# A change to a kernel

A Trainium2 kernel in raw Bass. Each change is traced through the code before it is run; then its result is given, and at the end why.

## The inputs

From the reference program:

~~~python
kernel_name = 'mk_xattn_ffn_d4_seqx_r8_1b00a1'
~~~

The reference program's inputs, by name, type and shape:

~~~text
x: float32 [32, 56, 128]
ctx_1024: float32 [32, 1500, 128]
mask_BxS2_ik0: int32 [32, 1500]
mask_BxS2_bk0: bool [32, 1500]
L0_xattn_Wq: float32 [128, 128]
L0_xattn_bq: float32 [128]
L0_xattn_Wk: float32 [128, 128]
L0_xattn_bk: float32 [128]
L0_ffn_gate_w: float32 [8, 128]
L0_ffn_gate_b: float32 [8]
L0_ffn_w1: float32 [8, 512, 128]
L0_ffn_b1: float32 [8, 512]
L0_ffn_w2: float32 [8, 128, 512]
L0_ffn_b2: float32 [8, 128]
L1_xattn_Wq: float32 [128, 128]
L1_xattn_bq: float32 [128]
L1_xattn_Wk: float32 [128, 128]
L1_xattn_bk: float32 [128]
L1_xattn_Wv: float32 [128, 128]
L1_xattn_bv: float32 [128]
L1_xattn_Wo: float32 [128, 128]
L1_xattn_bo: float32 [128]
L1_ffn_gate_w: float32 [128, 8]
L1_ffn_gate_b: float32 [8]
L1_ffn_w1: float32 [8, 128, 512]
L1_ffn_b1: float32 [8, 512]
L1_ffn_w2: float32 [8, 512, 128]
L1_ffn_b2: float32 [8, 128]
L2_xattn_w_q: float32 [128, 128]
L2_xattn_w_k: float32 [128, 128]
L2_xattn_w_v: float32 [128, 128]
L2_xattn_w_o: float32 [128, 128]
L2_ffn_w1: float32 [128, 512]
L2_ffn_b1: float32 [512]
L2_ffn_w2: float32 [512, 128]
L2_ffn_b2: float32 [128]
L3_xattn_ln_x_w: float32 [128]
L3_xattn_ln_x_b: float32 [128]
L3_xattn_ln_l_w: float32 [128]
L3_xattn_ln_l_b: float32 [128]
L3_xattn_Wq: float32 [128, 512]
L3_xattn_Wkv: float32 [128, 1024]
L3_xattn_q_scale: float32 [64]
L3_xattn_k_scale: float32 [64]
L3_xattn_Wo: float32 [512, 128]
L3_xattn_ln_o_w: float32 [128]
L3_xattn_ln_o_b: float32 [128]
L3_ffn_gate_w: float32 [2, 128]
L3_ffn_w1: float32 [2, 128, 512]
L3_ffn_b1: float32 [2, 512]
L3_ffn_w2: float32 [2, 512, 128]
L3_ffn_b2: float32 [2, 128]
L3_ffn_sw1: float32 [128, 512]
L3_ffn_sb1: float32 [512]
L3_ffn_sw2: float32 [512, 128]
L3_ffn_sb2: float32 [128]
~~~

## The kernel

This version passes the check below. Parts that the changes do not touch are left out, as marked.

~~~python
from contextlib import ExitStack
import concourse.bass as bass
from concourse import mybir
F32 = mybir.dt.float32
F32R = mybir.dt.float32r
I32 = mybir.dt.int32
ALU = mybir.AluOpType
ACT = mybir.ActivationFunctionType
AX = mybir.AxisListType
B, SQ, D = 32, 56, 128
SK = 1500
KT = 12
KP = SK // KT
TOK = B * SQ
NCH = 4
CH = TOK // NCH
NKC = 3
KC = SK // NKC
E, HID = 8, 512
HT = HID // D
TT = TOK // D
H16, DK = 16, 8
# ... lines 23 to 25 left out
HQ = H16 * SQ
RW = 2 * SQ
RT = HQ // RW
# ... lines 29 to 37 left out
def bcast(ap, n, at):
    shape = list(ap.shape)
    return ap.unsqueeze(at).broadcast_to(shape[:at] + [n] + shape[at:])
# ... lines 41 to 102 left out
        def bank(c):
            return s.ps[:, c, 0:len(tiles[c]) * D]
# ... lines 105 to 178 left out
def attention_one_head(nc, s, a, norm):
    PAIRS, NB = B // 2, 4
    QP = 64
    TG = KT // NKC
    with ExitStack() as ctx:
        def sb(name, shape, dt=F32):
            return ctx.enter_context(nc.sbuf_tensor(f"a0_{name}", shape, dt))
        sems = []
        def sem(name):
            sems.append(ctx.enter_context(nc.semaphore(f"a0_{name}")))
            return sems[-1]
        wq, wk, bias = sb("wq", [D, D]), sb("wk", [D, D]), sb("bias", [D, 2])
# ... lines 191 to 193 left out
        ctx_T = [sb(f"ctx_T{n}", [D, KT, KP]) for n in range(NB)]
        chunk_max, row_max, shift = sb("chunk_max", [D, NKC]), sb("row_max", [D, 1]), sb("shift", [D, 1])
        probs = sb("probs", [D, SK])
        chunk_sum, row_sum, inv = sb("chunk_sum", [D, NKC]), sb("row_sum", [D, 1]), sb("inv", [D, 1])
# ... lines 198 to 204 left out
        scores_made, chunk_maxed, maxed, shift_made, probs_made, summed, inverted = (
            sem(n) for n in ("scores_made", "chunk_maxed", "maxed", "shift_made", "probs_made", "summed", "inverted"))
# ... lines 207 to 211 left out
        def load_N(sp, b):
            keys = a["ctx_N"][b].rearrange("(p t) d -> p t d", t=KT)
# ... lines 214 to 243 left out
        def _(pe):
# ... lines 245 to 257 left out
            def scores(j):
                for u in range(2):
                    b = 2 * j + u
                    pe.wait_ge(T_loaded[b % NB], 16 * (b // NB) + 16)
                if j == 0:
                    pe.wait_ge(qbk_taken, 1)
                    pe.wait_ge(qk_taken, NCH)
                for k in range(NKC):
                    if j:
                        pe.wait_ge(probs_made, (j - 1) * NKC + k + 1)
                    for u in range(2):
                        b = 2 * j + u
                        mm = nc.tensor.matmul(s.ps[QP * u:QP * u + QP, k, 0:KC], qk_pad[:, b, :],
                                              ctx_T[b % NB][:, k * TG:(k + 1) * TG, :].rearrange("d t p -> d (t p)"),
                                              start=True, stop=True)
                    mm.then_inc(scores_made, 1)
# ... lines 274 to 283 left out
            def mix(j):
# ... lines 285 to 289 left out
                for t in range(KT):
                    if t % TG == 0:
                        pe.wait_ge(turned_taken, j * NKC + t // TG + 1)
                    for u in range(2):
                        mm = nc.tensor.matmul(s.ps[QP * u:QP * u + QP, 6, 0:D], probs_T[:, t, QP * u:QP * u + QP],
                                              ctx_N[(2 * j + u) % NB][:, t, :], start=(t == 0), stop=(t == KT - 1),
                                              skip_group_check=True)
# ... lines 297 to 332 left out
        def _(dve):
# ... lines 334 to 369 left out
            def add(j):
                dve.wait_ge(out_turned, j + 1)
                cols = s.x_T[:, j * 2 * SQ:(j + 1) * 2 * SQ].rearrange("d (u q) -> d u q", u=2)
# ... lines 373 to 385 left out
def mixture(nc, s, a, layer, norm, top2):
    with ExitStack() as ctx:
        def sb(name, shape, dt=F32):
            return ctx.enter_context(nc.sbuf_tensor(f"{layer}f_{name}", shape, dt))
        sems = []
        def sem(name):
            sems.append(ctx.enter_context(nc.semaphore(f"{layer}f_{name}")))
            return sems[-1]
# ... lines 394 to 419 left out
        with nc.Block() as block:
# ... lines 421 to 449 left out
            def _(dve):
# ... lines 451 to 456 left out
                for e in range(E):
                    ins = nc.vector.tensor_copy(b1_blocks[:, e, :, e], b1[:, e, :])
# ... lines 459 to 471 left out
                if top2:
                    nc.vector.tensor_tensor(best[:, :, :], logits[:, :, :], bcast(row_max[:, :], E, 2), ALU.subtract)\
                        .then_inc(exps_made, 1)
                    chain(nc.vector.scalar_tensor_tensor(logits[:, :, :], won[:, :, :], -1e38, logits[:, :, :],
                                                         ALU.mult, ALU.add))
# ... lines 477 to 479 left out
                    chain(nc.vector.tensor_tensor(won[:, :, :], won[:, :, :], best[:, :, :], ALU.mult))
                    chain(nc.vector.tensor_reduce(row_max[:, :], won[:, :, :], AX.X, ALU.add))
                    chain(nc.vector.reciprocal(row_max[:, :], row_max[:, :]))
                    chain(nc.vector.tensor_tensor(won[:, :, :], won[:, :, :], bcast(row_max[:, :], E, 2), ALU.mult))
# ... lines 484 to 491 left out
                chain(nc.vector.tensor_tensor(weight_lo[:, :], weight_T[:, :], weight_hi[:, :].bitcast(F32), ALU.subtract))
        hidden_made, hidden_taken, out_made, out_taken, spread_made, spread_taken = (
            sem(n) for n in ("hidden_made", "hidden_taken", "out_made", "out_taken", "spread_made", "spread_taken"))
        start_at_one(nc, [spread_taken, hidden_taken, out_taken, out_made])
        NT = E * HT
        with nc.Block() as block:
# ... lines 498 to 532 left out
            def _(act):
                with act.Fori(0, NCH) as c:
                    for e in range(E):
# ... lines 536 to 540 left out
                        nc.scalar.activation(spread[:, e % 2, :], s.ps[:, 5 + e % 2, 0:CH], ACT.Copy)\
                            .then_inc(spread_taken, 1)
            @block.vector
            def _(dve):
                with dve.Fori(0, NCH) as c:
                    for n in range(NT):
# ... lines 547 to 553 left out
                        nc.vector.scalar_tensor_tensor(hidden[:, n % 4, :], s.ps[:, n % 4, 0:CH],
                                                       neg_b1[:, e, n % HT:n % HT + 1], spread[:, e % 2, :],
                                                       ALU.max, ALU.mult).then_inc(hidden_taken, 1)
                    dve.wait_ge(out_made, 1 + c * NT + NT)
                    nc.vector.tensor_tensor(s.x_T[:, bass.ds(c * CH, CH)], s.x_T[:, bass.ds(c * CH, CH)],
                                            s.ps[:, 4, 0:CH], ALU.add).then_inc(out_taken, 1)
        clear(nc, sems)
def attention_16_heads(nc, s, a, layer, masked, biased):
    G, HPG = 4, 4
    GR, GC4 = HPG * DK, HPG * SQ
# ... lines 564 to 611 stand in the diff
        sems = []
        def sem(name):
            sems.append(ctx.enter_context(nc.semaphore(f"{layer}a_{name}")))
            return sems[-1]
        wk, wv = sb("wk", [D, D]), sb("wv", [D, D])
        wo_quad = sb("wo_quad", [D, 4, D])
        bias, bias_q, bias_k = sb("bias", [D, 1]), sb("bias_q", [D, 1]), sb("bias_k", [D, 1])
# ... lines 619 to 625 stand in the diff
            valid_dram = nc.dram_tensor(f"{layer}_valid", [B, SK], F32, kind="Internal").ap()
        prep_loaded, zeroed, cut, prep, q_split, terms_moved, masks_made, masks_stored = (
            sem(n) for n in ("prep_loaded", "zeroed", "cut", "prep", "q_split", "terms_moved", "masks_made",
                             "masks_stored"))
        with ExitStack() as early:
            wq = sb("wq", [D, D], on=early)
            q, q_hi, q_lo = sb("q", [D, TOK], on=early), sb("q_hi", [D, TOK], F32R, early), sb("q_lo", [D, TOK], F32R, early)
            if masked:
                mask_i = sb("mask_i", [B, SK], I32, early)
                neg_all, valid_all = sb("neg_all", [B, 2, SK], F32R, early), sb("valid_all", [B, SK], on=early)
            with nc.Block() as block:
                @block.gpsimd
                def _(pool):
# ... lines 639 to 641 left out
                    nc.gpsimd.memset(bias_q[:, :], 0.0).then_inc(zeroed, 1)
                    nc.gpsimd.memset(bias_k[:, :], 0.0).then_inc(zeroed, 1)
                    nc.gpsimd.memset(head_mask[:, :], 1.0).then_inc(zeroed, 1)
                    pool.wait_ge(zeroed, 6)
                    nc.gpsimd.affine_select(out=head_mask[:, :], in_=head_mask[:, :], compare_op=ALU.is_ge, fill=0.0,
                                            base=0, pattern=[[-DK, H16]], channel_multiplier=1).then_inc(cut, 1)
                    pool.wait_ge(cut, 1)
                    nc.gpsimd.affine_select(out=head_mask[:, :], in_=head_mask[:, :], compare_op=ALU.is_ge, fill=0.0,
# ... lines 650 to 656 stand in the diff
                    nc.vector.tensor_copy(sum_rows[:, :, :], bcast(s.ident[:, DK:D:32], 32, 2)).then_inc(prep, 1)
                @block.sync
                def _(sp):
                    n = 3
                    for w, name in ((wq, "WqT"), (wk, "WkT"), (wv, "WvT")):
                        sp.dma_start(w[:, :], a[f"{layer}_{name}"]).then_inc(prep_loaded, 16)
                    if masked:
                        sp.dma_start(mask_i[:, :], a["mask_T"]).then_inc(prep_loaded, 16)
                        n += 1
                    sp.wait_ge(zeroed, 6)
                    for j in range(4):
                        sp.dma_start(wo_quad[32 * j:32 * j + DK, :, :], a[f"{layer}_WoT"][j]).then_inc(prep_loaded, 16)
                        n += 1
                        if biased:
                            sp.dma_start(bv_quad[32 * j:32 * j + DK, :], a[f"{layer}_bv"][j]).then_inc(prep_loaded, 16)
                            n += 1
                    if biased:
                        for column, name in ((bias, "bo"), (bias_q, "bq"), (bias_k, "bk")):
                            sp.dma_start(column[:, :], a[f"{layer}_{name}"]).then_inc(prep_loaded, 16)
                            n += 1
                    sp.wait_ge(prep_loaded, 16 * n)
            project(nc, s, [(q, wq[:, :], s.xn, bias_q[:, 0:1], float(DK) ** -0.5)])
            with nc.Block() as block:
                @block.scalar
                def _(act):
                    nc.scalar.activation(q_hi[:, :], q[:, :], ACT.Copy).then_inc(q_split, 1)
                @block.vector
                def _(dve):
                    if masked:
                        nc.vector.tensor_scalar(valid_all[:, :], mask_i[:, :], 0.0, None, ALU.not_equal)\
                            .then_inc(masks_made, 1)
                        for k, part in enumerate(MASKED_PARTS):
                            nc.vector.tensor_scalar(neg_all[:, k, :], mask_i[:, :], 0.0, part, ALU.is_equal, ALU.mult)\
                                .then_inc(masks_made, 1)
                    dve.wait_ge(q_split, 1)
                    nc.vector.tensor_tensor(q_lo[:, :], q[:, :], q_hi[:, :].bitcast(F32), ALU.subtract).then_inc(q_split, 1)
                @block.sync
                def _(sp):
                    if masked:
                        sp.wait_ge(masks_made, 3)
                        sp.dma_start(valid_dram, valid_all[:, :]).then_inc(masks_stored, 16)
# ... lines 698 to 942 stand in the diff
                    take_keys(item)
                elif item[0] == "values":
                    take_values(item)
            def take_acc(b):
# ... lines 947 to 1030 stand in the diff
def output_projection(nc, s, name, heads_out, wo_quad, bv_quad, bias):
    with ExitStack() as ctx:
        biased, product_made, added = (ctx.enter_context(nc.semaphore(f"{name}_{n}"))
                                       for n in ("biased", "product_made", "added"))
        blocks = ExitStack()
        block = blocks.enter_context(nc.Block())
        @block.tensor
        def _(pe):
            for c in range(NCH):
                pe.wait_ge(biased, c + 1)
                for g in range(4):
                    mm = nc.tensor.matmul(s.ps[:, c, 0:CH], wo_quad[:, g, :], heads_out[:, g, c * CH:(c + 1) * CH],
# ... lines 1043 to 1045 left out
        def _(pool):
            for c in range(NCH):
                cols = heads_out[:, :, c * CH:(c + 1) * CH]
                nc.gpsimd.tensor_tensor(cols, cols, bcast(bv_quad[:, :], CH, 2), ALU.add).then_inc(biased, 1)
# ... lines 1050 to 1057 left out
def quantized(nc, s, a):
    with ExitStack() as ctx:
        def sb(name, shape, dt=F32):
            return ctx.enter_context(nc.sbuf_tensor(f"q2_{name}", shape, dt))
        def sem(name):
            return ctx.enter_context(nc.semaphore(f"q2_{name}"))
# ... lines 1064 to 1069 left out
        ready, hidden_made, scaled, step, cells, ends, sloped, out_made = (
            sem(n) for n in ("ready", "hidden_made", "scaled", "step", "cells", "ends", "sloped", "out_made"))
        start_at_one(nc, [scaled, step, out_made])
        STEPS = 12
        block = ctx.enter_context(nc.Block())
# ... lines 1075 to 1099 left out
        def _(pool):
            with pool.Fori(0, NCH) as c:
                pool.wait_ge(ends, c * 2 + 2)
                nc.gpsimd.tensor_tensor(y1[:, :, :], y1[:, :, :], y0[:, :, :], ALU.subtract).then_inc(sloped, 1)
                pool.wait_ge(sloped, c * 2 + 1)
                pool.wait_ge(step, 1 + c * STEPS + 5)
                nc.gpsimd.tensor_tensor(y1[:, :, :], y1[:, :, :], clamped[:, :, :], ALU.mult).then_inc(sloped, 1)
        @block.vector
        def _(dve):
            nc.vector.memset(quarter[:, :], 0.25).then_inc(ready, 1)
            nc.vector.tensor_scalar(b1[:, :], b1[:, :], 256.0, None, ALU.mult).then_inc(ready, 1)
            nc.vector.tensor_scalar(b2[:, :], b2[:, :], 256.0, None, ALU.mult).then_inc(ready, 1)
            with dve.Fori(0, NCH) as c:
                count = [0]
                def chain(ins):
                    count[0] += 1
                    ins.then_inc(step, 1)
# ... lines 1117 to 1136 left out
def routed(nc, s, a):
    NE = 3
    with ExitStack() as ctx:
        def sb(name, shape, dt=F32):
            return ctx.enter_context(nc.sbuf_tensor(f"r3_{name}", shape, dt))
        def sem(name):
            return ctx.enter_context(nc.semaphore(f"r3_{name}"))
# ... lines 1144 to 1220 left out
def attention_latents(nc, s, a):
    with ExitStack() as ctx:
        def sb(name, shape, dt=F32):
            return ctx.enter_context(nc.sbuf_tensor(f"l3_{name}", shape, dt))
        def sem(name):
            return ctx.enter_context(nc.semaphore(f"l3_{name}"))
        NP = 4
# ... lines 1228 to 1230 left out
        wq, wk, wkT, wv = sb("wq", [D, HID]), sb("wk", [D, HID]), sb("wkT", [D, NP, D]), sb("wv", [D, HID])
# ... lines 1232 to 1240 left out
        with ExitStack() as sub:
            def tmp(name, shape, dt=F32):
                return sub.enter_context(nc.sbuf_tensor(f"l3_{name}", shape, dt))
# ... lines 1244 to 1247 left out
            inv = tmp("q_inv", [H8, CH])
# ... lines 1249 to 1251 left out
            made, step, q_made, squared, norms_made, std, spread_made = (
                sub.enter_context(nc.semaphore(f"l3q_{n}")) for n in
                ("made", "step", "q_made", "squared", "norms_made", "std", "spread_made"))
            with nc.Block() as block:
# ... lines 1256 to 1303 left out
                def _(dve):
# ... lines 1305 to 1308 left out
                    for c in range(NCH):
# ... lines 1310 to 1317 left out
                        for j in range(NP):
                            dve.wait_ge(spread_made, 4 * c + j + 1)
                            cols = q[:, j, c * CH:(c + 1) * CH]
# ... lines 1321 to 1352 left out
        G = sb("G", [D, HQ3])
# ... lines 1354 to 1360 left out
        inv, mixed, mixed_lat = sb("inv", [D, NP * SQ]), sb("mixed", [D, HQ3]), sb("mixed_lat", [D, HQ3])
        heads = sb("heads", [D, NP, SQ])
        loaded = [sem("even_loaded"), sem("odd_loaded")]
# ... lines 1364 to 1375 left out
        def rows(t):
# ... lines 1377 to 1516 left out
            def scores(b, u, more, between):
                for t in range(T):
                    if more and t == T - 1:
                        latents_may_turn(b + 1)
                    score_product(b, u, t)
                    if t in between:
                        between[t]()
                    if more and t >= T - 1 - NG:
                        turn_context(b + 1, 1 - u, t - (T - 1 - NG))
# ... lines 1526 to 1690 left out
            def scores(b, u, between):
                for t in range(T):
                    scale_scores(b, u, t)
                    if t >= 2:
                        raise_top(b, t - 1)
                    if t in between:
                        between[t]()
                raise_top(b, KT)
            def maxima(b):
                dve.wait_ge(top_turned, b + 1)
                nc.vector.tensor_reduce(neg_max[:, :], s.ps[0:2 * SQ, 4, 0:NP * KP].rearrange("p (j k) -> p j k", j=NP),
                                        AX.X, ALU.max, negate=True).then_inc(maxed, 1)
                dve.wait_ge(maxed, b + 1)
                nc.vector.tensor_tensor(diag[:, :, :], bcast(s.ident[0:2 * SQ, 0:2 * SQ], NP, 1),
                                        bcast(neg_max[:, :], 2 * SQ, 2), ALU.mult).then_inc(diag_made, 1)
# ... lines 1706 to 1777 left out
def build(nc, a, out_T):
    with ExitStack() as ctx:
        def sb(name, shape, dt=F32):
            return ctx.enter_context(nc.sbuf_tensor(name, shape, dt))
        def sem(name):
            return ctx.enter_context(nc.semaphore(name))
        s = Shared()
        s.ps = ctx.enter_context(nc.psum_tensor("ps", [D, 8, 512], F32))
        s.x_T, s.xn, s.ident, s.ones = sb("x_T", [D, TOK]), sb("xn", [D, TOK]), sb("ident", [D, D]), sb("ones", [D, D])
        s.average, s.eps = sb("average", [D, D]), sb("eps", [D, 1])
        s.means_made, s.centred, s.squared, s.vars_made, s.std_made, s.inverted, s.spread_made, s.scaled = (
            sem(n) for n in ("means_made", "centred", "squared", "vars_made", "std_made", "inverted", "spread_made",
                             "scaled"))
# ... lines 1791 to 1872 left out
~~~

## The check

Each version is built for the chip and then run in the instruction-level simulator with its race detector on. The run must end, and the outputs must be finite and agree with the reference within bounds. A version can fail by a data race, a semaphore race, a deadlock, NaN or inf, wrong values, a read of memory that it has not written, or a refusal by the build. The simulator fills memory that was never written with NaN and refuses most reads of bytes that still belong to an earlier tile.

## Change 1, to the kernel above

~~~diff
--- before.py
+++ after.py
@@ -564,48 +564,49 @@
     KQ = 3 * GR
     SHIFT = KQ + (2 if masked else 0)
     KS = SHIFT + 2
-    KT2 = KT // 2
-    HALF = SK // 2
-    NQ, NPR, GT = 3, 6, 3
-    NV, NK, ROWS = 3, NKC, RT * NKC
-    ND = NK + ROWS
-    NL = 2 if masked else 1
-    PIECES = 4 if masked else 3
-    row_slots = [2, 2, 2, 2, 3, 3, 3, 3, 2, 2, 0, 0]
-    key_slots = {0: 0, 4: 1, 6: 2}
-    value_slots = {2: 0, 5: 1, 8: 2}
-    step_items, first_row = [], 0
-    for t in range(KT):
-        rows = [("rows", 1, n) for n in range(first_row, first_row + row_slots[t])]
-        first_row += row_slots[t]
-        rows[1:1] = ([("keys", 2, key_slots[t])] if t in key_slots else []) + \
-            ([("values", 1, value_slots[t])] if t in value_slots else [])
-        step_items.append(rows)
-    scratch = [("keys", 0, n) for n in range(NK)] + [("keys", 1, n) for n in range(NK)]
-    scratch += [("values", 0, n) for n in range(NV)] + [("rows", 0, n) for n in range(ROWS)]
-    prologue = list(scratch)
+    NQ, NKB, NPR, GT = 3, 3, 6, 3
+    PAIRS, SINGLES = RT, RT // 2
+    ROWS = PAIRS + SINGLES
+    PIECES = 13 if masked else 12
+    before_scores = [("rows", 1, 0), ("keys", 2, 0), ("rows", 1, 1)]
+    step_items = [[("rows", 1, n)] for n in range(2, ROWS)] + [[], []]
+    step_items[2].append(("values", 1, 0))
+    step_items[3].append(("keys", 2, 1))
+    step_items[4].append(("sums", -1, 0))
+    step_items[5].append(("values", 1, 1))
+    step_items[11].append(("turn", 1, 0))
+    def of_batch(b, items):
+        return [(kind, b + ahead, n) for kind, ahead, n in items if 0 <= b + ahead < B]
+    prologue = [("keys", b, n) for b in range(2) for n in range(2)] + [("values", 0, n) for n in range(2)]
+    prologue += [("rows", 0, n) for n in range(ROWS)] + [("turn", 0, 0)]
+    scratch = list(prologue)
     for b in range(B):
-        scratch += [(kind, b + ahead, n) for t in range(KT) for kind, ahead, n in step_items[t] if b + ahead < B]
+        scratch += of_batch(b, before_scores)
+        for t in range(KT):
+            scratch += of_batch(b, step_items[t])
+    scratch += [("sums", B - 1, 0)]
     place = {item: k for k, item in enumerate(scratch)}
+    made = {item: k + 1 for k, item in enumerate(scratch)}
     by_dve, by_act = {}, {}
     for item in scratch:
         if item[0] == "values":
             by_act[item] = len(by_act) + 1
         else:
             by_dve[item] = len(by_dve) + 1
-    made = {item: k + 1 for k, item in enumerate(scratch)}
     def bank(item):
-        return 4 + place[item] % 2
-    def wait_for_bank(pe, item):
+        return 4 + place[item] % 2 * 2
+    def wait_for_banks(pe, item):
         k = place[item]
         if k >= 2 and scratch[k - 2] in by_act:
             pe.wait_ge(scratch_act, by_act[scratch[k - 2]])
         elif k >= 2:
             pe.wait_ge(scratch_dve, by_dve[scratch[k - 2]])
-    def row_of(n):
-        return n % RT, n // RT
-    def in_step(b, t):
-        return [(kind, b + ahead, n) for kind, ahead, n in step_items[t] if b + ahead < B]
+    def halves_of_row(n):
+        if n < PAIRS:
+            return [(n, 0), (n, 1)]
+        return [(2 * (n - PAIRS), 2), (2 * (n - PAIRS) + 1, 2)]
+    def key_cols(n):
+        return slice(0, 2 * KC) if n == 0 else slice(2 * KC, SK)
     with ExitStack() as ctx:
         def sb(name, shape, dt=F32, on=ctx):
             return on.enter_context(nc.sbuf_tensor(f"{layer}a_{name}", shape, dt))
@@ -619,7 +620,7 @@
         bv_quad = sb("bv_quad", [D, 4])
         head_mask, group_mask = sb("head_mask", [D, H16]), sb("group_mask", [D, HPG])
         sum_rows = sb("sum_rows", [D, 4, 32])
-        q_terms = sb("q_terms", [KQ, G, TOK], F32R)
+        q_dram = nc.dram_tensor(f"{layer}_q", [3, D, TOK], F32, kind="Internal").ap()
         valid = s.xn
         if masked:
             neg_dram = nc.dram_tensor(f"{layer}_neg", [B, 2, SK], F32, kind="Internal").ap()
@@ -650,7 +651,7 @@
                                             base=DK - 1, pattern=[[DK, H16]], channel_multiplier=-1).then_inc(cut, 1)
                 @block.vector
                 def _(dve):
-                    nc.vector.memset(s.ps[:, 6, 0:4 * SQ], 0.0).then_inc(prep, 1)
+                    nc.vector.memset(s.ps[:, 3, 0:4 * SQ], 0.0).then_inc(prep, 1)
                     dve.wait_ge(cut, 2)
                     nc.vector.tensor_reduce(group_mask[:, :], head_mask[:, :].rearrange("p (g h) -> p h g", h=HPG), AX.X,
                                             ALU.add).then_inc(prep, 1)
@@ -698,245 +699,243 @@
                         sp.dma_start(neg_dram, neg_all[:, :, :].bitcast(F32)).then_inc(masks_stored, 16)
                     sp.wait_ge(q_split, 2)
                     for k, part in enumerate((q_hi, q_hi, q_lo)):
-                        for g in range(G):
-                            sp.dma_start(q_terms[k * GR:(k + 1) * GR, g, :].bitcast(F32),
-                                         part[g * GR:(g + 1) * GR, :].bitcast(F32)).then_inc(terms_moved, 16)
-                    sp.wait_ge(terms_moved, 16 * 3 * G)
+                        sp.dma_start(q_dram[k], part[:, :].bitcast(F32)).then_inc(terms_moved, 16)
+                    sp.wait_ge(terms_moved, 48)
                     if masked:
                         sp.wait_ge(masks_stored, 32)
         heads_out = sb("heads_out", [D, 4, TOK])
         ctx_T = [sb(f"ctx_T{u}", [D, KT, KP]) for u in range(2)]
-        k_full = [sb(f"k_full{n}", [D, KC]) for n in range(2)]
+        k_full = sb("k_full", [D, SK])
         k_hi, k_lo = sb("k_hi", [D, SK], F32R), sb("k_lo", [D, SK], F32R)
-        keys = [sb(f"keys{u}", [KS, G, SK], F32R) for u in range(2)]
+        keys = [sb(f"keys{n}", [KS, G, SK], F32R) for n in range(NKB)]
+        q_terms = [sb(f"q_terms{u}", [KQ, G, SQ]) for u in range(2)]
         queries = [sb(f"queries{n}", [KS, G, GC4], F32R) for n in range(NQ)]
         v = [sb(f"v{u}", [KP, KT, H16, DK + 1]) for u in range(2)]
-        chunk_max = sb("chunk_max", [RW, RT, NKC])
+        chunk_max = sb("chunk_max", [RW, RT, 2])
         max_col = sb("max_col", [RW, RT])
         max_hi, max_lo = sb("max_hi", [RT, 2, RW], F32R), sb("max_lo", [RT, 2, RW], F32R)
         probs = [sb(f"probs{n}", [KP, HQ]) for n in range(NPR)]
         acc, inv = sb("acc", [D, 4 * SQ]), sb("inv", [D, 4 * SQ])
         ones_set, products, scratch_dve, scratch_act = (
             sem(n) for n in ("ones_set", "products", "scratch_dve", "scratch_act"))
-        ctx_loaded, valid_loaded = [sem("even_loaded"), sem("odd_loaded")], sem("valid_loaded")
-        first_half = [sem(f"first_half{g}") for g in range(G)]
-        second_half = [sem(f"second_half{g}") for g in range(G)]
-        k_hi_made, k_lo_made, queries_made, max_made, max_turned, max_split, row_moved, scores_made = (
-            sem(n) for n in ("k_hi_made", "k_lo_made", "queries_made", "max_made", "max_turned", "max_split",
-                             "row_moved", "scores_made"))
-        probs_made, probs_used, acc_taken, sums_made, inverted, normed = (
-            sem(n) for n in ("probs_made", "probs_used", "acc_taken", "sums_made", "inverted", "normed"))
+        ctx_loaded, terms_loaded = [[sem(f"{what}_loaded{u}") for u in range(2)] for what in ("ctx", "terms")]
+        valid_loaded, keys_moved = sem("valid_loaded"), sem("keys_moved")
+        k_hi_made, k_lo_made, queries_made, max_made, hi_split, row_moved, scores_made = (
+            sem(n) for n in ("k_hi_made", "k_lo_made", "queries_made", "max_made", "hi_split", "row_moved", "scores_made"))
+        probs_made, probs_used, acc_taken, normed = (
+            sem(n) for n in ("probs_made", "probs_used", "acc_taken", "normed"))
         batches = ExitStack()
         block = batches.enter_context(nc.Block())
         @block.sync
         def _(sp):
             def load_context(b):
                 if b >= 2:
-                    sp.wait_ge(products, made[("values", b - 2, NV - 1)])
+                    sp.wait_ge(products, made[("values", b - 2, 1)])
                 sp.dma_start(ctx_T[b % 2][:, :, :], a["ctx_T"][b].rearrange("d (t p) -> d t p", t=KT))\
                     .then_inc(ctx_loaded[b % 2], 16)
             def load_valid(b):
                 if b:
-                    sp.wait_ge(scratch_dve, by_dve[("keys", b - 1, NK - 1)])
-                sp.dma_start(valid[:, 0:SK], a_valid[b:b + 1].broadcast_to([D, SK])).then_inc(valid_loaded, 16)
-            def move_keys(b, half):
-                cols = slice(half * HALF, (half + 1) * HALF)
-                landed = second_half if half else first_half
+                    sp.wait_ge(scratch_dve, by_dve[("keys", b - 1, 1)])
+                sp.dma_start(valid[:, 0:SK], valid_dram[b:b + 1].broadcast_to([D, SK])).then_inc(valid_loaded, 16)
+            def load_terms(b):
                 if b >= 2:
-                    sp.wait_ge(scores_made, (b - 2) * KT + (half + 1) * KT2)
-                sp.wait_ge(k_lo_made, b * NK + (NK if half else 2))
+                    sp.wait_ge(queries_made, (b - 1) * G)
+                for k in range(3):
+                    sp.dma_start(q_terms[b % 2][k * GR:(k + 1) * GR, :, :],
+                                 q_dram[k, :, b * SQ:(b + 1) * SQ].rearrange("(g r) q -> r g q", g=G))\
+                        .then_inc(terms_loaded[b % 2], 16)
+            def move_keys(b):
+                if b >= NKB:
+                    sp.wait_ge(scores_made, (b - NKB + 1) * KT * 2)
                 if b == 0:
-                    sp.wait_ge(ones_set, 2 + NQ)
+                    sp.wait_ge(ones_set, NKB + NQ)
+                if masked:
+                    sp.dma_start(keys[b % NKB][KQ:KQ + 2, :, :].bitcast(F32), bcast(neg_dram[b], G, 1))\
+                        .then_inc(keys_moved, 16)
+                sp.wait_ge(k_lo_made, b * 2 + 2)
                 for g in range(G):
                     for k, part in enumerate((k_hi, k_lo, k_hi)):
-                        sp.dma_start(keys[b % 2][k * GR:(k + 1) * GR, g, cols].bitcast(F32),
-                                     part[g * GR:(g + 1) * GR, cols].bitcast(F32)).then_inc(landed[g], 16)
-                    if masked:
-                        sp.dma_start(keys[b % 2][KQ:KQ + 2, g, cols].bitcast(F32), neg_dram[b, :, cols]).then_inc(landed[g], 16)
+                        sp.dma_start(keys[b % NKB][k * GR:(k + 1) * GR, g, :].bitcast(F32),
+                                     part[g * GR:(g + 1) * GR, :].bitcast(F32)).then_inc(keys_moved, 16)
             def move_maxima(b):
-                sp.wait_ge(max_split, b * 2 + 2)
+                sp.wait_ge(scratch_dve, by_dve[("turn", b, 0)])
                 if b >= NQ:
-                    sp.wait_ge(scores_made, (b - NQ) * KT + KT)
+                    sp.wait_ge(scores_made, (b - NQ + 1) * KT * 2)
                 for k, part in enumerate((max_hi, max_lo)):
                     sp.dma_start(queries[b % NQ][SHIFT + k:SHIFT + k + 1, :, :].bitcast(F32), part[:, b % 2, :].bitcast(F32))\
                         .then_inc(row_moved, 16)
             if masked:
-                a_valid = valid_dram
                 load_valid(0)
             load_context(0)
+            load_terms(0)
+            load_terms(1)
             load_context(1)
-            move_keys(0, 0)
-            move_keys(0, 1)
+            move_keys(0)
             if masked:
                 load_valid(1)
-            move_keys(1, 0)
+            move_keys(1)
             if masked:
                 load_valid(2)
+            load_terms(2)
             load_context(2)
             move_maxima(0)
             for b in range(B):
-                if b + 1 < B:
-                    move_keys(b + 1, 1)
                 if b + 2 < B:
-                    move_keys(b + 2, 0)
+                    move_keys(b + 2)
                 if b + 3 < B:
                     load_context(b + 3)
                     if masked:
                         load_valid(b + 3)
+                    load_terms(b + 3)
                 if b + 1 < B:
                     move_maxima(b + 1)
         @block.gpsimd
         def _(pool):
             def take_keys_lo(b, n):
-                cols = slice(n * KC, (n + 1) * KC)
-                pool.wait_ge(k_hi_made, b * NK + n + 1)
-                nc.gpsimd.tensor_tensor(k_lo[:, cols], k_full[(b * NK + n) % 2][:, :], k_hi[:, cols].bitcast(F32), ALU.subtract)\
+                cols = key_cols(n)
+                pool.wait_ge(k_hi_made, b * 2 + n + 1)
+                nc.gpsimd.tensor_tensor(k_lo[:, cols], k_full[:, cols], k_hi[:, cols].bitcast(F32), ALU.subtract)\
                     .then_inc(k_lo_made, 1)
-                pool.wait_ge(k_lo_made, b * NK + n + 1)
+                pool.wait_ge(k_lo_made, b * 2 + n + 1)
             def spread_queries(b):
+                pool.wait_ge(terms_loaded[b % 2], 48 * (b // 2) + 48)
                 if b >= NQ:
-                    pool.wait_ge(scores_made, (b - NQ) * KT + KT)
+                    pool.wait_ge(scores_made, (b - NQ + 1) * KT * 2)
                 for g in range(G):
                     nc.gpsimd.tensor_tensor(queries[b % NQ][0:KQ, g, :].rearrange("p (h q) -> p h q", h=HPG),
-                                            bcast(q_terms[:, g, b * SQ:(b + 1) * SQ].bitcast(F32), HPG, 1),
+                                            bcast(q_terms[b % 2][:, g, :], HPG, 1),
                                             bcast(group_mask[0:KQ, :], SQ, 2), ALU.mult).then_inc(queries_made, 1)
                 pool.wait_ge(queries_made, b * G + G)
-            for u in range(2):
-                nc.gpsimd.memset(keys[u][KQ:KS, :, :].bitcast(F32), 1.0).then_inc(ones_set, 1)
+            for n in range(NKB):
+                nc.gpsimd.memset(keys[n][KQ:KS, :, :].bitcast(F32), 1.0).then_inc(ones_set, 1)
             for n in range(NQ):
                 nc.gpsimd.memset(queries[n][KQ:KS, :, :].bitcast(F32), 1.0).then_inc(ones_set, 1)
-            pool.wait_ge(ones_set, 2 + NQ)
+            pool.wait_ge(ones_set, NKB + NQ)
             for u in range(2):
                 nc.gpsimd.memset(v[u][:, :, :, DK:DK + 1], 1.0).then_inc(ones_set, 1)
-            pool.wait_ge(ones_set, 4 + NQ)
-            spread_queries(0)
-            for n in range(NK):
-                take_keys_lo(0, n)
-            spread_queries(1)
-            for n in range(NK):
-                take_keys_lo(1, n)
-            for b in range(B - 2):
-                spread_queries(b + 2)
-                for n in range(NK):
-                    take_keys_lo(b + 2, n)
+            pool.wait_ge(ones_set, NKB + NQ + 2)
+            for b in range(B):
+                spread_queries(b)
+                for n in range(2):
+                    take_keys_lo(b, n)
         @block.tensor
         def _(pe):
             def keys_product(item):
                 kind, b, n = item
                 if n == 0:
                     pe.wait_ge(ctx_loaded[b % 2], b // 2 * 16 + 16)
-                wait_for_bank(pe, item)
-                nc.tensor.matmul(s.ps[:, bank(item), 0:KC], wk[:, :],
-                                 ctx_T[b % 2][:, :, :].rearrange("d t p -> d (t p)")[:, n * KC:(n + 1) * KC],
-                                 start=True, stop=True).then_inc(products, 1)
+                wait_for_banks(pe, item)
+                for k in ((0, 1), (2,))[n]:
+                    mm = nc.tensor.matmul(s.ps[:, bank(item) + k % 2, 0:KC], wk[:, :],
+                                          ctx_T[b % 2][:, :, :].rearrange("d t p -> d (t p)")[:, k * KC:(k + 1) * KC],
+                                          start=True, stop=True)
+                mm.then_inc(products, 1)
             def values_product(item):
                 kind, b, n = item
-                wait_for_bank(pe, item)
-                for t in range(4):
-                    mm = nc.tensor.matmul(s.ps[0:KP, bank(item), t * D:(t + 1) * D], ctx_T[b % 2][:, 4 * n + t, :],
-                                          wv[:, :], start=True, stop=True, skip_group_check=True)
+                wait_for_banks(pe, item)
+                for t in (range(8), range(8, KT))[n]:
+                    mm = nc.tensor.matmul(s.ps[0:KP, bank(item) + t // 4 % 2, t % 4 * D:(t % 4 + 1) * D],
+                                          ctx_T[b % 2][:, t, :], wv[:, :], start=True, stop=True, skip_group_check=True)
                 mm.then_inc(products, 1)
             def score_rows(item):
                 kind, b, n = item
-                r, k = row_of(n)
-                g = r // 2
                 if n == 0:
                     pe.wait_ge(queries_made, b * G + G)
-                if k == 0 and r % 2 == 0:
-                    pe.wait_ge(first_half[g], (b + 1) * 16 * PIECES)
-                elif k == 1 and r % 2 == 0:
-                    pe.wait_ge(second_half[g], (b + 1) * 16 * PIECES)
-                wait_for_bank(pe, item)
-                nc.tensor.matmul(s.ps[0:RW, bank(item), 0:KC], queries[b % NQ][0:SHIFT, g, r % 2 * RW:(r % 2 + 1) * RW],
-                                 keys[b % 2][0:SHIFT, g, k * KC:(k + 1) * KC], start=True, stop=True).then_inc(products, 1)
+                    pe.wait_ge(keys_moved, (b + 1) * 16 * PIECES)
+                wait_for_banks(pe, item)
+                for half, (r, k) in enumerate(halves_of_row(n)):
+                    mm = nc.tensor.matmul(s.ps[0:RW, bank(item) + half, 0:KC],
+                                          queries[b % NQ][0:SHIFT, r // 2, r % 2 * RW:(r % 2 + 1) * RW],
+                                          keys[b % NKB][0:SHIFT, r // 2, k * KC:(k + 1) * KC], start=True, stop=True)
+                mm.then_inc(products, 1)
+            def turn(item):
+                kind, b, n = item
+                wait_for_banks(pe, item)
+                pe.wait_ge(max_made, b + 1)
+                nc.tensor.transpose(s.ps[0:RT, bank(item), 0:RW], max_col[:, :], s.ident[0:RW, 0:RW]).then_inc(products, 1)
+            def spread_sums(item):
+                kind, b, n = item
+                wait_for_banks(pe, item)
+                pe.wait_ge(acc_taken, b + 1)
+                nc.tensor.matmul(s.ps[:, bank(item), 0:4 * SQ], sum_rows[:, :, :].rearrange("p j i -> p (j i)"),
+                                 acc[:, :], start=True, stop=True).then_inc(products, 1)
             def make(item):
                 if item[0] == "keys":
                     keys_product(item)
                 elif item[0] == "values":
                     values_product(item)
+                elif item[0] == "rows":
+                    score_rows(item)
+                elif item[0] == "turn":
+                    turn(item)
                 else:
-                    score_rows(item)
-            def turn(b):
-                pe.wait_ge(max_made, b + 1)
-                if b >= 3:
-                    pe.wait_ge(normed, b - 2)
-                nc.tensor.transpose(s.ps[0:RT, 7, 0:RW], max_col[:, :], s.ident[0:RW, 0:RW]).then_inc(max_turned, 1)
-            def scores(b, t):
-                if t == 0:
+                    spread_sums(item)
+            def scores(b, t, h):
+                i = (b * KT + t) * 2 + h
+                if t == 0 and h == 0:
                     pe.wait_ge(row_moved, b * 32 + 32)
-                if b * KT + t >= 2:
-                    pe.wait_ge(probs_made, b * KT + t - 1)
-                for g in range(G):
-                    mm = nc.tensor.matmul(s.ps[0:KP, 2 * (t % 2) + g // 2, g % 2 * GC4:(g % 2 + 1) * GC4],
-                                          keys[b % 2][:, g, t * KP:(t + 1) * KP], queries[b % NQ][:, g, :],
+                if i >= 3:
+                    pe.wait_ge(probs_made, i - 2)
+                for g in (2 * h, 2 * h + 1):
+                    mm = nc.tensor.matmul(s.ps[0:KP, i % 3, g % 2 * GC4:(g % 2 + 1) * GC4],
+                                          keys[b % NKB][:, g, t * KP:(t + 1) * KP], queries[b % NQ][:, g, :],
                                           start=True, stop=True, skip_group_check=True)
                 mm.then_inc(scores_made, 1)
             def values(b, t):
-                pe.wait_ge(probs_made, b * KT + t + 1)
+                pe.wait_ge(probs_made, (b * KT + t) * 2 + 2)
                 if t == 0 and b:
                     pe.wait_ge(acc_taken, b)
-                if t % 4 == 0:
-                    pe.wait_ge(scratch_act, by_act[("values", b, t // 4)])
+                if t % 8 == 0:
+                    pe.wait_ge(scratch_act, by_act[("values", b, t // 8)])
                 if b == 0 and t == 0:
-                    pe.wait_ge(ones_set, 4 + NQ)
+                    pe.wait_ge(ones_set, NKB + NQ + 2)
                 for h in range(H16):
                     j, c = h % 4, h // 4
-                    mm = nc.tensor.matmul(s.ps[32 * j:32 * j + DK + 1, 6, c * SQ:(c + 1) * SQ], v[b % 2][:, t, h, :],
+                    mm = nc.tensor.matmul(s.ps[32 * j:32 * j + DK + 1, 3, c * SQ:(c + 1) * SQ], v[b % 2][:, t, h, :],
                                           probs[t % NPR][:, h * SQ:(h + 1) * SQ], start=(t == 0 and c == 0),
                                           stop=(t == KT - 1), skip_group_check=True)
                 mm.then_inc(probs_used, 1)
-            def spread_sums(b):
-                pe.wait_ge(acc_taken, b + 1)
-                if b:
-                    pe.wait_ge(normed, b)
-                nc.tensor.matmul(s.ps[:, 7, 256:256 + 4 * SQ], sum_rows[:, :, :].rearrange("p j i -> p (j i)"),
-                                 acc[:, :], start=True, stop=True, skip_group_check=True).then_inc(sums_made, 1)
             for item in prologue:
                 make(item)
-            turn(0)
             for b in range(B):
+                for item in of_batch(b, before_scores[:2]):
+                    make(item)
+                if b:
+                    for n in range(KT - GT, KT):
+                        values(b - 1, n)
+                for item in of_batch(b, before_scores[2:]):
+                    make(item)
                 for t in range(KT):
-                    items = in_step(b, t)
-                    for item in items[:1]:
+                    scores(b, t, 0)
+                    for item in of_batch(b, step_items[t][:1]):
                         make(item)
-                    scores(b, t)
-                    for item in items[1:2]:
-                        make(item)
-                    if t == 1 and b:
-                        for n in range(KT - GT, KT):
-                            values(b - 1, n)
+                    scores(b, t, 1)
                     if t > GT and (t - 1) % GT == 0:
                         for n in range(t - 1 - GT, t - 1):
                             values(b, n)
-                    for item in items[2:]:
+                    for item in of_batch(b, step_items[t][1:]):
                         make(item)
-                    if t == KT - 2 and b:
-                        spread_sums(b - 1)
-                    if t == KT - 1 and b + 1 < B:
-                        turn(b + 1)
             for n in range(KT - GT, KT):
                 values(B - 1, n)
-            spread_sums(B - 1)
+            spread_sums(("sums", B - 1, 0))
         @block.scalar
         def _(act):
             def take_keys(item):
                 kind, b, n = item
-                cols = slice(n * KC, (n + 1) * KC)
+                cols = key_cols(n)
                 act.wait_ge(scratch_dve, by_dve[item])
-                if b:
-                    for g in range(G):
-                        if n < 2:
-                            act.wait_ge(first_half[g], b * 16 * PIECES)
-                        if n:
-                            act.wait_ge(second_half[g], b * 16 * PIECES)
-                nc.scalar.activation(k_hi[:, cols], k_full[(b * NK + n) % 2][:, :], ACT.Copy).then_inc(k_hi_made, 1)
+                if b and n == 0:
+                    act.wait_ge(keys_moved, b * 16 * PIECES)
+                nc.scalar.activation(k_hi[:, cols], k_full[:, cols], ACT.Copy).then_inc(k_hi_made, 1)
             def take_values(item):
                 kind, b, n = item
-                if b >= 2:
+                if b >= 2 and n == 0:
                     act.wait_ge(probs_used, (b - 2) * KT + KT)
                 act.wait_ge(products, made[item])
-                nc.scalar.activation(v[b % 2][:, 4 * n:4 * n + 4, :, 0:DK],
-                                     s.ps[0:KP, bank(item), :].rearrange("p (t h d) -> p t h d", t=4, h=H16),
+                banks = 2 - n
+                nc.scalar.activation(v[b % 2][:, 8 * n:8 * n + 4 * banks, :, 0:DK],
+                                     s.ps[0:KP, bank(item):bank(item) + banks, :].rearrange("p b (t h d) -> p (b t) h d",
+                                                                                            t=4, h=H16),
                                      ACT.Copy).then_inc(scratch_act, 1)
             def take(item):
                 if item[0] == "keys":
@@ -947,84 +946,96 @@
                 act.wait_ge(probs_used, b * KT + KT)
                 if b:
                     act.wait_ge(normed, b)
-                nc.scalar.activation(acc[:, :], s.ps[:, 6, 0:4 * SQ], ACT.Copy).then_inc(acc_taken, 1)
+                nc.scalar.activation(acc[:, :], s.ps[:, 3, 0:4 * SQ], ACT.Copy).then_inc(acc_taken, 1)
             for item in prologue:
                 take(item)
             for b in range(B):
+                for item in of_batch(b, before_scores):
+                    take(item)
+                if b:
+                    take_acc(b - 1)
                 for t in range(KT):
-                    act.wait_ge(scores_made, b * KT + t + 1)
-                    if b * KT + t >= NPR:
-                        act.wait_ge(probs_used, b * KT + t - NPR + 1)
-                    nc.scalar.activation(probs[t % NPR][:, :].rearrange("p (h c) -> p h c", h=2),
-                                         s.ps[0:KP, 2 * (t % 2):2 * (t % 2) + 2, 0:HQ // 2], ACT.Exp)\
-                        .then_inc(probs_made, 1)
-                    for item in in_step(b, t):
+                    for h in range(2):
+                        i = (b * KT + t) * 2 + h
+                        act.wait_ge(scores_made, i + 1)
+                        if h == 0 and b * KT + t >= NPR:
+                            act.wait_ge(probs_used, b * KT + t - NPR + 1)
+                        nc.scalar.activation(probs[t % NPR][:, h * HQ // 2:(h + 1) * HQ // 2], s.ps[0:KP, i % 3, 0:HQ // 2],
+                                             ACT.Exp).then_inc(probs_made, 1)
+                    for item in of_batch(b, step_items[t]):
                         take(item)
-                    if t == 2 and b:
-                        take_acc(b - 1)
             take_acc(B - 1)
         @block.vector
         def _(dve):
             def empty_keys(item):
                 kind, b, n = item
-                cols = slice(n * KC, (n + 1) * KC)
+                cols = key_cols(n)
                 dve.wait_ge(products, made[item])
-                if b * NK + n >= 2:
-                    dve.wait_ge(k_lo_made, b * NK + n - 1)
+                if b:
+                    dve.wait_ge(k_lo_made, (b - 1) * 2 + n + 1)
+                product = s.ps[:, bank(item):bank(item) + 2 - n, 0:KC]
+                full = k_full[:, cols].rearrange("p (k c) -> p k c", c=KC)
                 if masked:
                     if n == 0:
                         dve.wait_ge(valid_loaded, 16 * b + 16)
-                    nc.vector.scalar_tensor_tensor(k_full[(b * NK + n) % 2][:, :], s.ps[:, bank(item), 0:KC], bias_k[:, 0:1],
-                                                   valid[:, cols], ALU.add, ALU.mult).then_inc(scratch_dve, 1)
+                    nc.vector.scalar_tensor_tensor(full, product, bias_k[:, 0:1],
+                                                   valid[:, cols].rearrange("p (k c) -> p k c", c=KC), ALU.add, ALU.mult)\
+                        .then_inc(scratch_dve, 1)
                 else:
-                    nc.vector.tensor_scalar(k_full[(b * NK + n) % 2][:, :], s.ps[:, bank(item), 0:KC], bias_k[:, 0:1], None, ALU.add)\
-                        .then_inc(scratch_dve, 1)
+                    nc.vector.tensor_scalar(full, product, bias_k[:, 0:1], None, ALU.add).then_inc(scratch_dve, 1)
             def empty_rows(item):
                 kind, b, n = item
-                r, k = row_of(n)
                 if n == 0 and b:
                     dve.wait_ge(max_made, b)
                 dve.wait_ge(products, made[item])
-                nc.vector.tensor_reduce(chunk_max[:, r, k:k + 1], s.ps[0:RW, bank(item), 0:KC], AX.X, ALU.max)\
+                product = s.ps[0:RW, bank(item):bank(item) + 2, 0:KC]
+                if n < PAIRS:
+                    ins = nc.vector.tensor_reduce(chunk_max[:, n, 0:1], product, AX.XY, ALU.max)
+                else:
+                    r = 2 * (n - PAIRS)
+                    ins = nc.vector.tensor_reduce(chunk_max[:, r:r + 2, 1], product, AX.X, ALU.max)
+                ins.then_inc(scratch_dve, 1)
+                if n == ROWS - 1:
+                    dve.wait_ge(scratch_dve, by_dve[item])
+                    if b:
+                        dve.wait_ge(products, made[("turn", b - 1, 0)])
+                    nc.vector.tensor_reduce(max_col[:, :], chunk_max[:, :, :], AX.X, ALU.max, negate=True)\
+                        .then_inc(max_made, 1)
+            def split_maxima(item):
+                kind, b, n = item
+                turned = s.ps[0:RT, bank(item), 0:RW]
+                dve.wait_ge(products, made[item])
+                if b >= 2:
+                    dve.wait_ge(row_moved, (b - 2) * 32 + 32)
+                nc.vector.tensor_copy(max_hi[:, b % 2, :], turned).then_inc(hi_split, 1)
+                dve.wait_ge(hi_split, b + 1)
+                nc.vector.tensor_tensor(max_lo[:, b % 2, :], turned, max_hi[:, b % 2, :].bitcast(F32), ALU.subtract)\
                     .then_inc(scratch_dve, 1)
+            def norm(item):
+                kind, b, n = item
+                dve.wait_ge(products, made[item])
+                nc.vector.reciprocal(inv[:, :], s.ps[:, bank(item), 0:4 * SQ]).then_inc(scratch_dve, 1)
+                dve.wait_ge(scratch_dve, by_dve[item])
+                nc.vector.tensor_tensor(heads_out[:, :, b * SQ:(b + 1) * SQ], acc[:, :].rearrange("p (c q) -> p c q", c=4),
+                                        inv[:, :].rearrange("p (c q) -> p c q", c=4), ALU.mult).then_inc(normed, 1)
             def empty(item):
                 if item[0] == "keys":
                     empty_keys(item)
                 elif item[0] == "rows":
                     empty_rows(item)
-            def maxima(b):
-                dve.wait_ge(scratch_dve, by_dve[("rows", b, ROWS - 1)])
-                if b:
-                    dve.wait_ge(max_turned, b)
-                nc.vector.tensor_reduce(max_col[:, :], chunk_max[:, :, :], AX.X, ALU.max, negate=True).then_inc(max_made, 1)
-            def split(b):
-                dve.wait_ge(max_turned, b + 1)
-                if b >= 2:
-                    dve.wait_ge(row_moved, (b - 2) * 32 + 32)
-                nc.vector.tensor_copy(max_hi[:, b % 2, :], s.ps[0:RT, 7, 0:RW]).then_inc(max_split, 1)
-                dve.wait_ge(max_split, b * 2 + 1)
-                nc.vector.tensor_tensor(max_lo[:, b % 2, :], s.ps[0:RT, 7, 0:RW], max_hi[:, b % 2, :].bitcast(F32),
-                                        ALU.subtract).then_inc(max_split, 1)
-            def norm(b):
-                dve.wait_ge(sums_made, b + 1)
-                nc.vector.reciprocal(inv[:, :], s.ps[:, 7, 256:256 + 4 * SQ]).then_inc(inverted, 1)
-                dve.wait_ge(inverted, b + 1)
-                nc.vector.tensor_tensor(heads_out[:, :, b * SQ:(b + 1) * SQ], acc[:, :].rearrange("p (c q) -> p c q", c=4),
-                                        inv[:, :].rearrange("p (c q) -> p c q", c=4), ALU.mult).then_inc(normed, 1)
+                elif item[0] == "turn":
+                    split_maxima(item)
+                elif item[0] == "sums":
+                    norm(item)
             for item in prologue:
                 empty(item)
-            maxima(0)
-            split(0)
             for b in range(B):
+                for item in of_batch(b, before_scores):
+                    empty(item)
                 for t in range(KT):
-                    for item in in_step(b, t):
+                    for item in of_batch(b, step_items[t]):
                         empty(item)
-                if b + 1 < B:
-                    maxima(b + 1)
-                    split(b + 1)
-                if b:
-                    norm(b - 1)
-            norm(B - 1)
+            norm(("sums", B - 1, 0))
         batches.close()
         output_projection(nc, s, layer, heads_out, wo_quad, bv_quad, bias[:, 0:1])
         clear(nc, sems)
~~~

### Trace

1. Hunks in order.
- Constants: scratch items use bank pairs, `4 + place[item] % 2 * 2` (4-5 or 6-7). New kinds are "turn" and "sums". `NKB = 3`, `PIECES = 13 if masked else 12`.
- `q_terms` leaves early SBUF for `q_dram`. The accumulator memset moves from bank 6 to bank 3.
- Buffers: `keys` 2→3, one `k_full` [D, SK], two small `q_terms`, `chunk_max` with 2 columns. One `keys_moved` replaces `first_half[g]`/`second_half[g]`.
- sync: `load_terms`, `move_keys(b)` with the neg DMA first, `move_maxima`.
- gpsimd: `spread_queries` and `take_keys_lo` per batch, two key parts.
- tensor: two-bank products, scores by half step in banks 0, 1, 2, accumulator in bank 3.
- scalar: Exp per half, values copied from up to two banks.
- vector: two-bank reductions, `split_maxima` and `norm` as scratch items.

2. Space per partition. Keys add 24000 bytes, `k_full` goes from 4000 to 6000, `q_terms` goes from 28672 to 1792, and `chunk_max` loses 32. The net is -912 bytes, and the early scope also shrinks. No growth.

3. PSUM banks. Scores take i%3 = 0..2, the accumulator bank 3, and scratch 4..7. A scores half is 2×224 = 448 columns and fits one bank. `pe.wait_ge(probs_made, i - 2)` for i=3 waits for 1, which is half 0, the previous user of bank 0. Closed.
Bank 3 may be rewritten by `project`, whose body is left out. The memset only keeps the unused partitions finite, and `sum_rows` selects row 32j+8 alone. Nothing printed makes those rows non-finite.

4. Scratch order. The prologue is keys (0,0),(0,1),(1,0),(1,1), values (0,0),(0,1), rows 0..11, turn 0. Batch 0 then has rows(1,0), keys(2,0), rows(1,1), and steps 0..9 carry rows 2..11. Step 2 adds values(2..)? The item is `("values", 1, 0)`, hence values(1,0); step 3 adds keys(2,1), step 4 sums(b-1), step 5 values(1,1), step 11 turn(1). PE issues `[:1]` and then `[1:]`, which is the list order. `wait_for_banks` looks at k-2, the last user of the same pair. Single-bank tails lie inside their pair. Closed.

5. Could the engines deadlock? `move_keys(2)` needs `k_lo_made` 6, so keys(2,1) at step 3 of batch 0. Act reaches keys(2,0) and waits `keys_moved` 416, supplied by `move_keys(1)` issued before the loop. `move_maxima(1)` waits for turn(1) at step 11 of batch 0. Before batch 1's scores, keys(3,0) needs `valid_loaded` 64, `ctx_loaded` of 3 and `keys_moved` 624, all issued in sync's iteration 0 before `move_maxima(1)`. In the middle, `move_keys(b+2)` waits for scores of batch b-1 only. At the end, `of_batch` drops items past 31 and the final sums follow the last values. No cycle.

6. DVE counts. `turn` and `sums` each add one `scratch_dve`. In `norm` the reciprocal adds it and `inv` is read after `by_dve[item]`; the multiply adds `normed`, which `take_acc` waits for. `chunk_max` is reused after `max_made` b, and `max_col` after turn b-1. Closed.

7. Shared DMA semaphores. The Trainium skill's DMA page says that DMAs of one queue do not complete in order, and that two in flight on one semaphore can let a threshold pass early. So each needs a proof that one group has been waited for before the next is issued.
- `terms_loaded[u]`: `load_terms(b)` waits `queries_made` (b-1)*G, so batch b-2 has been consumed. Closed.
- `row_moved`: `move_maxima(b)` waits turn(b), which PE makes after scores(b-1,0,0) and its `pe.wait_ge(row_moved, (b-1)*32+32)`. Closed.
- `valid_loaded`: load b follows keys(b-1,1), which follows the wait for 16*b. Closed.

8. `keys_moved`. Are the pieces of b all landed before any of b+1 is issued? The twelve key pieces are issued after `sp.wait_ge(k_lo_made, b * 2 + 2)`. That needs `k_hi_made`, and act does `if b and n == 0: act.wait_ge(keys_moved, b * 16 * PIECES)` first. Those would be ordered.
The masked piece is different. `sp.dma_start(keys[b % NKB][KQ:KQ + 2, :, :].bitcast(F32), ...).then_inc(keys_moved, 16)` stands before the `k_lo_made` wait.

9. First trip, masked. `move_keys(0)` issues neg(0) and, once `k_lo_made` is 2, twelve pieces: 208 in total. `load_valid(1)` waits only for DVE's keys(0,1), already implied. `move_keys(1)` has b < NKB and b != 0, so it has no wait before neg(1), which goes out while the twelve are in flight.
PE's rows(0,0) waits `keys_moved` 208. Twelve pieces of batch 0 plus neg(1) also give 12*16 + 16 = 208, with one batch-0 piece outstanding. Act's wait for 208 before keys(1,0) rewrites `k_hi` has the same hole: the outstanding DMA may still be reading `k_hi`.

10. Does another wait cover it later? In iteration 0, `move_keys(2)` follows `move_maxima(0)`, which depends on rows of batch 0 and a wait for 208, not 416. Neg(2) can thus mix with batch 1's pieces. From b=3 the only guard is `scores_made` of batch b-3. In the removed code the neg pieces came after `k_lo_made`, on the per-group semaphores that act had awaited. The hole is new.

11. Is masked used? The calls are in left-out lines. The masked branches and the `mask_T` input are carried in full, so a masked layer is very likely. Without it, step 8's ordering closes.

12. Forecast. Banks, counts, space and progress hold. The fault is the early neg DMA on the shared `keys_moved`: the waits for 208, 416 and so on can be met by increments of the next batch. A data race on `keys` and `k_hi` follows from the same hole, but the ambiguous wait is the root and should be reported first, as a semaphore race.

Verdict before the run: it fails with a semaphore race (chance of passing: 17 in 100).

### Result

The version failed with a semaphore race.

~~~text
SemaphoreRace: Activation (I-15388) waits for semaphore $174 L1a_keys_moved >= 208, which can be met by SP (I-3106) (incremented it to 16), SP (I-3108) (incremented it to 32), SP (I-3109) (incremented it to 48), SP (I-3110) (incremented it to 64), SP (I-3111) (incremented it to 80), SP (I-3112) (incremented it to 96), SP (I-3113) (incremented it to 112), SP (I-3114) (incremented it to 128), SP (I-3115) (incremented it to 144), SP (I-3116) (incremented it to 160), SP (I-3117) (incremented it to 176), SP (I-3118) (incremented it to 192), SP (I-3119) (incremented it to 208) and also by SP (I-3108) (incremented it to 32), SP (I-3109) (incremented it to 48), SP (I-3110) (incremented it to 64), SP (I-3111) (incremented it to 80), SP (I-3112) (incremented it to 96), SP (I-3113) (incremented it to 112), SP (I-3114) (incremented it to 128), SP (I-3115) (incremented it to 144), SP (I-3116) (increm
~~~

## Trying a fix

Steps 8 and 9 found it. Activation I-15388 is `take_keys` for batch 1; I-3106, then I-3108 to I-3119, are batch 0's thirteen pieces. The second list is cut before neg(1) could show. The neg DMA must follow the `k_lo_made` wait.

~~~diff
--- before.py
+++ after.py
@@ -750,8 +750,8 @@
                 if b == 0:
                     sp.wait_ge(ones_set, NKB + NQ)
+                sp.wait_ge(k_lo_made, b * 2 + 2)
                 if masked:
                     sp.dma_start(keys[b % NKB][KQ:KQ + 2, :, :].bitcast(F32), bcast(neg_dram[b], G, 1))\
                         .then_inc(keys_moved, 16)
-                sp.wait_ge(k_lo_made, b * 2 + 2)
                 for g in range(G):
                     for k, part in enumerate((k_hi, k_lo, k_hi)):
~~~

`k_lo_made` at 2b+2 follows `k_hi_made`, which follows Activation's wait for 208b. All thirteen increments of batch b therefore come after those of batch b-1, for the tensor engine's wait too. `PIECES`, sync's order and the space stay as they are, and no new wait can close a cycle. The remaining risk is a second fault hidden behind this one, in the bank pairs or in a left-out line; the printed waits on the other DMA semaphores hold. Chance of passing: 82 in 100.

The patched version passed the check.

The run confirms the cause and the repair in the simulator; the patched version was not run on a chip. The patch cures the fault: it restores the missing order, and the count of 13 pieces still holds. It gives up the early issue of the mask piece, which can no longer overlap the making of its own batch's keys. Sync's DMAs keep their order, but sync's order does not stay wholly as it was: the `k_lo_made` wait now stands ahead of the mask piece. The printed code shows no other place with this slip.

## Why change 1 failed

Among DMAs in flight on one semaphore, an increment that a wait did not count is safe only if ordered after that wait or after the increments it counted; neg(1) was ordered after neither. The Trainium skill's DMA page supports this for DMAs in flight on one semaphore. Before the change, every key and mask piece followed `k_lo_made`.

A chip can be harmed (not run): an early pass lets `k_hi` be rewritten under a pending read, or lets scores read missing key rows.

The trace in hindsight. The forecast was right; steps 8 and 9 decided it. Step 1 is false at "`q_terms` leaves early SBUF": the removed line `sb("q_terms", [KQ, G, TOK], F32R)` has no `early`, so it lay in `ctx`. Step 2's "the early scope also shrinks" is false of the early tensors, none of which changes; what falls while that scope is open is the space beside them, by the old `q_terms`. Its net of -912 bytes recounts. Step 5's "only" holds for the `scores_made` wait alone: `move_keys(b+2)` also waits for its own batch's `k_lo_made`, which closes no cycle. Step 10 is false at "the only guard": sync has also passed `move_maxima(b-2)` and its wait for that turn, which still does not cover batch b-1's pieces. Step 11 had to guess that masked is used, since the calls are left out; the message's 208, which is 13 times 16, settles it. The data race of step 12 shares this root, and the patched version passed without one.

To carry over. When one semaphore counts the DMAs of batch after batch, check for each DMA, not for the batch as a whole, that its increment is ordered after every earlier batch's wait that it could help to meet, or after all the increments that the wait counts; a piece moved ahead of its batch's wait can lose that order.
